# A change to a kernel

A Trainium2 kernel in raw Bass. Each change is traced through the code before it is run; then its result is given, and at the end why.

## The inputs

From the reference program:

~~~python
kernel_name = 'mk_macaron_d1_jaxref_r8_591c04'
~~~

The reference program's inputs, by name, type and shape:

~~~text
L0_attn_x: float32 [4, 512, 128]
L0_attn_Wa: float32 [128, 16]
L0_attn_ba: float32 [16]
L0_attn_We: float32 [128, 16]
L0_attn_be: float32 [16]
L0_attn_Wi: float32 [128, 128]
L0_attn_Wo: float32 [128, 128]
L0_attn_Wv: float32 [128, 128]
L0_attn_Wout: float32 [128, 128]
L0_attn_chi: float32 [16]
L0_attn_beta_p: float32 [16]
L0_attn_iv_p: float32 [16]
L0_attn_ov_p: float32 [16]
L0_ffn_gate_w: float32 [128, 8]
L0_ffn_Wg: float32 [8, 128, 256]
L0_ffn_Wu: float32 [8, 128, 256]
L0_ffn_Wd: float32 [8, 256, 128]
~~~

## The kernel

This version passes the check below. Parts that the changes do not touch are left out, as marked.

~~~python
import math
from contextlib import ExitStack
import concourse.bass as bass
from concourse import mybir
P = 128
F32 = mybir.dt.float32
F32R = mybir.dt.float32r
F16 = mybir.dt.float16
BF16 = mybir.dt.bfloat16
U32 = mybir.dt.uint32
I32 = mybir.dt.int32
ALU = mybir.AluOpType
# ... lines 13 to 17 left out
class Steps:
    def __init__(self, eng, sem, turn=0, per=0):
        self.eng, self.sem, self.before, self.n, self.per = eng, sem, turn * per, 0, per
    def did(self, ins):
        self.n += 1
        ins.then_inc(self.sem, 1)
    def settle(self):
        self.eng.wait_ge(self.sem, self.before + self.n)
    def end_turn(self):
        assert self.n == self.per, (self.n, self.per)
def macaron_block(nc, x_in, Wa, ba, We, be, Wi, Wo, Wv, Wout, chi, beta_p, iv_p, ov_p, gate_w, Wg, Wu, Wd, out):
    B, S, D = x_in.shape
    H = Wa.shape[1]
    DH = D // H
    E, _, I = Wg.shape
    K = max(1, int(S / E * 2))
    C = S // P
    CL = C // 2
    T = B * C
    BE = B * E
    MI = I // P
    G = 4
    HG = H // G
    PARTS = 4
    ROWS = PARTS * DH
    TILE = P // 2
    MAX_ROW = TILE - 1
    PAIRS = HG // 2
    VW = 32
    SCORE_SCALE = 1.0 / math.sqrt(DH)
    assert D == P and K == P and S == 512 and DH == 8 and H == 16 and MI == 2 and E == 8 and BE == 32
    with ExitStack() as ctx:
        def sb(name, shape, dt=F32):
            return ctx.enter_context(nc.sbuf_tensor(name, shape, dt))
        def sem(name):
            return ctx.enter_context(nc.semaphore(name))
# ... lines 54 to 60 stand in the diff
        gate_sb = sb("gate_sb", [P, E])
        wi_sb = sb("wi_sb", [P, D])
        wo_sb = sb("wo_sb", [P, D])
        wvae_sb = sb("wvae_sb", [P, D + 2 * H])
        bias_row = sb("bias_row", [P, D + 2 * H])
        wout_sb = sb("wout_sb", [P, D])
# ... lines 67 to 71 left out
        wd_sb = sb("wd_sb", [P, 2, MI, D])
        x = sb("x", [P, T, D])
        xn = sb("xn", [P, T, D])
        xn_hi = sb("xn_hi", [P, T, D], F16)
        xn_lo = sb("xn_lo", [P, T, D], F16)
        xnT = sb("xnT", [P, B, S])
        norm_eps = sb("norm_eps", [P, 1])
        stats = sb("stats", [P, T, 6])
        mean_var = sb("mean_var", [P, T, 2])
        std = sb("std", [P, T])
        rstd = sb("rstd", [P, T])
# ... lines 83 to 103 left out
        down_out = sb("down_out", [P, B * K])
        weighted = sb("weighted", [P, B, D])
        part_hi = sb("part_hi", [P, 2, 2, S], F32R)
        part_lo = sb("part_lo", [P, 2, 2, S], F32R)
        v_end, g_end = T * (D + 2 * H), T * (D + 4 * H)
        vae_and_gates = sb("vae_and_gates", [P, g_end + T * 2 * H])
        vae = vae_and_gates[:, 0:v_end].rearrange("p (t f) -> p t f", t=T)
# ... lines 111 to 129 left out
        combinedT = xnT
# ... lines 131 to 135 left out
        moeT = combined[:].rearrange("p (b c) d -> p b (c d)", b=B)
        w_rot = sb("w_rot", [P, D])
        hp = sb("hp", [P, 16])
        row_i = sb("row_i", [P, 2], I32)
        parts_dram = nc.dram_tensor("parts_dram", [2, B, H, DH, PARTS, S], F32, kind="Internal").ap()
        k_rows_dram = nc.dram_tensor("k_rows_dram", [TILE - ROWS, G * PAIRS * S], F32, kind="Internal").ap()
        ps = ctx.enter_context(nc.psum_tensor("ps", [P, 8, 512], F32))
        consts_made = sem("consts_made")
        pool_consts = sem("pool_consts")
        ident_made = sem("ident_made")
        eps_made = sem("eps_made")
        attention_consts = sem("attention_consts")
        ones_row_made, k_rows_stored, k_rows_filled = sem("ones_row_made"), sem("k_rows_stored"), sem("k_rows_filled")
        x_loaded = [sem(f"x_loaded{b}") for b in range(B)]
        gate_loaded = sem("gate_loaded")
        attn_weights_loaded = sem("attn_weights_loaded")
        out_stored = sem("out_stored")
        def by(n, name):
            return [sem(f"{name}{i}") for i in range(n)]
        dve_norm, var_ready, std_ready = by(3, "dve_norm"), by(3, "var_ready"), by(3, "std_ready")
        xn_ready, xn_turned, xnT_ready = by(3, "xn_ready"), by(3, "xn_turned"), by(3, "xnT_ready")
        pool_halves, halves_ready = by(2, "pool_halves"), by(2, "halves_ready")
        logits_ready, dve_route, shifted_ready = by(2, "logits_ready"), by(2, "dve_route"), by(2, "shifted_ready")
        exp_ready, affinity_ready, affinity_turned = by(2, "exp_ready"), by(2, "affinity_ready"), by(2, "affinity_turned")
        threshold_ready, threshold_turned = by(2, "threshold_ready"), by(2, "threshold_turned")
        marks_ready, marks_counted, pool_facts, facts_ready = (
            by(2, "marks_ready"), by(2, "marks_counted"), by(2, "pool_facts"), by(2, "facts_ready"))
        slot_ready = by(2, "slot_ready")
        pick_ready, gathered, picked_ready = by(2, "pick_ready"), by(2, "gathered"), by(2, "picked_ready")
        facts_gathered, slot_facts_ready = by(2, "facts_gathered"), by(2, "slot_facts_ready")
        expert_loaded = [by(2, f"expert_loaded{l}_") for l in range(2)]
        w_hi_ready, w_lo_ready = by(2, "w_hi_ready"), by(2, "w_lo_ready")
        gate_up_done, silu_ready = by(2, "gate_up_done"), by(2, "silu_ready")
        hidden_ready = by(2, "hidden_ready")
        down_done = by(2, "down_done")
        down_copied, down_turned = by(2, "down_copied"), by(2, "down_turned")
        weighted_ready = by(2, "weighted_ready")
        place_ready = by(2, "place_ready")
# ... lines 174 to 180 stand in the diff
        gate_exp_ready, gate_one_ready, gates_ready = sem("gate_exp_ready"), sem("gate_one_ready"), sem("gates_ready")
        swap_ready, wout_swapped, dve_rot, act_rot, rot_ready = (
            sem("swap_ready"), sem("wout_swapped"), sem("dve_rot"), sem("act_rot"), sem("rot_ready"))
        stacks_loaded, max_rows_loaded = by(G, "stacks_loaded"), by(G, "max_rows_loaded")
        max_scores_ready = sem("max_scores_ready")
        max_taken = sem("max_taken")
        max_turned, max_rows_ready = sem("max_turned"), sem("max_rows_ready")
        scores_ready = sem("scores_ready")
        probs_ready = sem("probs_ready")
        probs_used = sem("probs_used")
        values_ready = sem("values_ready")
        heads_copied = sem("heads_copied")
        heads_turned = sem("heads_turned")
        dve_heads = sem("dve_heads")
        heads_normed = sem("heads_normed")
        combined_turned, combinedT_ready = sem("combined_turned"), sem("combinedT_ready")
        attention_out, x_attended = sem("attention_out"), sem("x_attended")
# ... lines 198 to 202 left out
        MAX_UNITS = HG * C
        EXP_UNITS = C * HG
        STACK_DMAS = 2 * 2 * 16
        def ring_bank(step, u):
            return (MAX_UNITS * step + u) % RING
        def max_unit(u):
            return u // HG, (u + 1) % HG
        def ring_wait(n, step, u, first_step):
            return n * MAX_UNITS + (u + 1 + (RING - 1 if step == first_step and u == 0 else 0))
        TURN_BANK, OUT_BANK = (0, 0, 0, 4), (1, 1, 1, 5)
        HEADS_AT, TURN_AT = 3, 4
        NORM_AT = 9
        def after(i, o, per, more=0):
# ... lines 216 to 221 stand in the diff
            return ((2, 3), (0, 7))[b % 2]
        block = ctx.enter_context(nc.Block())
        @block.sync
        def _(sp):
            for b in range(B):
                sp.dma_start(x[:, b * C:(b + 1) * C, :], x_in[b].rearrange("(c p) d -> p c d", p=P)).then_inc(x_loaded[b], 16)
            sp.dma_start(gate_sb[:], gate_w).then_inc(gate_loaded, 16)
            def load_expert(l, e, u):
                sp.dma_start(w_gu[:, u:u + 1, 0, :], Wg.rearrange("e d i -> d e i")[:, bass.ds(e, 1), :]).then_inc(expert_loaded[l][u], 16)
                sp.dma_start(w_gu[:, u:u + 1, 1, :], Wu.rearrange("e d i -> d e i")[:, bass.ds(e, 1), :]).then_inc(expert_loaded[l][u], 16)
                sp.dma_start(wd_sb[:, u:u + 1], Wd.rearrange("e (m p) d -> p e m d", p=P)[:, bass.ds(e, 1)]).then_inc(expert_loaded[l][u], 16)
            load_expert(0, 0, 0)
            load_expert(0, 1, 1)
            for dst, src in ((wi_sb[:], Wi), (wo_sb[:], Wo), (wvae_sb[:, 0:D], Wv), (wvae_sb[:, D:D + H], Wa),
                             (wvae_sb[:, D + H:], We), (wout_sb[:], Wout),
                             (bias_row[:, D:D + H], ba.rearrange("(a h) -> a h", a=1).broadcast_to([P, H])),
                             (bias_row[:, D + H:], be.rearrange("(a h) -> a h", a=1).broadcast_to([P, H]))):
                sp.dma_start(dst, src).then_inc(attn_weights_loaded, 16)
            for n, param in enumerate((beta_p, iv_p, ov_p, chi)):
                each_row = param.rearrange("(h r a) -> h r a", r=1, a=1).broadcast_to([H, DH, 1])
                sp.dma_start(head_params[:, n:n + 1], each_row).then_inc(attn_weights_loaded, 16)
            sp.wait_ge(consts_made, 7)
            quarter_rows = k_rows_dram.rearrange("r (q n t) -> (r q) n t", q=4, t=S // 2)
            sp.dma_start(quarter_rows, zeros[:].bitcast(F32).unsqueeze(1).broadcast_to([P, 4, S // 2])).then_inc(k_rows_stored, 16)
# ... lines 246 to 252 stand in the diff
                        sp.wait_ge(down_done[l], 2 * i + (u - 1))
                        load_expert(l, 2 * i + u, u)
            load_experts(0)
            def store_parts(b):
                for half, (parts, ready, stored) in enumerate(((part_hi, qk_hi_ready, hi_stored), (part_lo, qk_lo_ready, lo_stored))):
                    for qk in range(2):
                        blocks = parts_dram[qk, b].rearrange("h d (m n) t -> m n (h d) t", m=2)
                        sp.wait_ge(ready, 2 * b + qk + 1)
                        twice = blocks[half] if qk == 0 else blocks[:, half]
                        sp.dma_start(twice.rearrange("n r t -> r n t"),
                                     parts[:, b % 2, qk, :].bitcast(F32).unsqueeze(1).broadcast_to([P, 2, S])).then_inc(stored[b % 2][qk], 16)
            def load_stacks(b, g):
                for qk, stack in enumerate((q_stack, k_stack)):
                    rows = parts_dram[qk].rearrange("b (g pp jj) d a t -> g jj b (d a) pp t", g=G, pp=PAIRS)
                    for jj in range(2):
                        sp.dma_start(stack[TILE * jj:TILE * jj + ROWS, g].bitcast(F32),
                                     rows[g, jj, bass.ds(b, 1)].squeeze(0)).then_inc(stacks_loaded[g], 16)
            def load_max_rows(n, g):
                sp.wait_ge(max_rows_ready, n + 1)
                for jj in range(2):
                    row = q_stack[TILE * jj + MAX_ROW:TILE * jj + TILE, g]
                    sp.dma_start(row.bitcast(F32).rearrange("r pp (c t) -> r (pp c) t", c=C),
                                 max_rows[2 * C * jj:2 * C * (jj + 1), g % 2, :].bitcast(F32)).then_inc(max_rows_loaded[g], 16)
            sp.wait_ge(k_rows_stored, 32)
            sp.wait_ge(gate_up_done[0], 2 * MI * E)
            for jj in range(2):
                sp.dma_start(k_stack[TILE * jj + ROWS:TILE * jj + TILE].bitcast(F32).rearrange("r g pp t -> r (g pp t)"),
                             k_rows_dram).then_inc(k_rows_filled, 16)
            store_parts(0)
            for qk in range(2):
                sp.wait_ge(hi_stored[0][qk], 16)
                sp.wait_ge(lo_stored[0][qk], 16)
# ... lines 285 to 292 left out
            for u in range(2):
                for qk in range(2):
                    sp.wait_ge(hi_stored[u][qk], 16 * B // 2)
                    sp.wait_ge(lo_stored[u][qk], 16 * B // 2)
            with sp.Fori(0, B - 1) as b:
                for step in range(1, G + 1):
                    n = b * G + step
                    sp.wait_ge(scores_ready, n * EXP_UNITS + 1)
                    load_stacks(b + 1, (step + 3) % G)
                    load_max_rows(n + 1, (step + 1) % G)
            for step in range(1, G - 1):
                load_max_rows((B - 1) * G + step + 1, step + 1)
            sp.wait_ge(down_done[0], E)
            load_expert(1, 0, 0)
# ... lines 307 to 313 stand in the diff
        def _(pool):
            for counter, start in head_starts:
                pool.sem_inc(counter, start)
            nc.gpsimd.memset(norm_eps[:], LN_EPS).then_inc(eps_made, 1)
            nc.gpsimd.memset(ident[:], 0.0).then_inc(pool_consts, 1)
            nc.gpsimd.memset(ones[:], 1.0).then_inc(pool_consts, 1)
            nc.gpsimd.memset(ones_row[:], 1.0).then_inc(ones_row_made, 1)
            pool.wait_ge(pool_consts, 1)
            nc.gpsimd.affine_select(out=ident[:], in_=ident[:], compare_op=ALU.not_equal, fill=1.0, base=0,
# ... lines 323 to 328 left out
            nc.gpsimd.iota(token_row[:], pattern=[[1, S]], base=0, channel_multiplier=0,
                           allow_small_or_imprecise_dtypes=True).then_inc(consts_made, 1)
            nc.gpsimd.iota(row_i[:, 0:1], pattern=[[0, 1]], base=0, channel_multiplier=1).then_inc(consts_made, 1)
            nc.gpsimd.memset(zeros[:], 0.0).then_inc(consts_made, 1)
# ... lines 333 to 336 left out
            def attention_constants():
                nc.gpsimd.memset(bias_row[:, 0:D], 0.0).then_inc(pool_consts, 1)
                nc.gpsimd.memset(v_ext[:], 0.0).then_inc(pool_consts, 1)
                pool.wait_ge(pool_consts, 4)
                nc.gpsimd.memset(v_ext[:, :, :, :, DH + 1:DH + 2], 1.0).then_inc(attention_consts, 1)
            def halves(l):
                for b in range(B):
                    t = slice(b * C, (b + 1) * C)
                    pool.wait_ge(xn_ready[2 * l], C * (b + 1))
                    nc.gpsimd.tensor_copy(xn_hi[:, t], xn[:, t]).then_inc(pool_halves[l], 1)
                    pool.wait_ge(pool_halves[l], b + 1)
                    nc.gpsimd.tensor_tensor(xn_lo[:, t], xn[:, t], xn_hi[:, t], ALU.subtract).then_inc(halves_ready[l], 1)
            def affinity_parts(l):
# ... lines 350 to 355 left out
                for n in range(3):
                    for cl in range(CL):
                        last = nc.gpsimd.tensor_copy(parts[:, cl, :, :, 2 + n], sources[n][:, cl])
                        last.then_inc(pool_facts[l] if n < 2 else facts_ready[l], 1)
# ... lines 360 to 381 left out
            pool.wait_ge(attention_consts, 1)
            pool.wait_ge(gates_ready, 2)
            def extend_values(b):
                for g in range(G):
# ... lines 386 to 390 left out
                    nc.gpsimd.tensor_tensor(v_ext[:, g, :, :, 0:DH], v, ex.broadcast_to([P, C, HG, DH]), ALU.mult).then_inc(values_ready, 1)
# ... lines 392 to 399 left out
        def _(act):
            def root(n, b):
                t = slice(b * C, (b + 1) * C)
                act.wait_ge(var_ready[n], C * (b + 1))
                nc.scalar.activation(std[:, t], mean_var[:, t, 1], ACT.Sqrt, bias=norm_eps[:]).then_inc(std_ready[n], 1)
            def copy_xnT(n, b):
                act.wait_ge(xn_turned[n], b + 1)
                nc.scalar.copy(xnT[:, b, :], ps[:, b, :]).then_inc(xnT_ready[n], 1)
# ... lines 408 to 413 left out
            def round_weights(l, i, o):
# ... lines 415 to 418 left out
                nc.scalar.copy(w_hi[:, u].rearrange("p k i -> p (k i)"), w_gu[:, u].rearrange("p k i -> p (k i)")).then_inc(w_hi_ready[l], 1)
# ... lines 420 to 428 left out
            def copy_picked(l, b, hf):
                act.wait_ge(gathered[l], B * hf + b + 1)
                for bank, picked in zip(pick_banks(b, hf), (picked_hi, picked_lo)):
                    nc.scalar.copy(picked[:, EH * hf:EH * hf + EH, b, :],
                                   ps[:, bank, :].rearrange("p (e s) -> p e s", e=EH)).then_inc(picked_ready[l], 1)
            def experts(l):
                def silus(i, o):
                    for m in range(MI):
                        act.wait_ge(gate_up_done[l], after(i, o, 2 * MI, 2 * m + 1))
                        act.wait_ge(hidden_ready[l], after(i, o, MI, m + 1))
# ... lines 439 to 445 stand in the diff
                copy_picked(l, 1, 1)
                silus(0, 1)
                copy_picked(l, 2, 1)
                copy_picked(l, 3, 1)
# ... lines 450 to 457 left out
                        round_weights(l, i, o + 1)
                copy_down(0, E - 2)
                silus(0, E - 1)
# ... lines 461 to 467 stand in the diff
                if b < B - 1:
                    root(0, b + 1)
                copy_xnT(0, b)
            route(0)
            experts(0)
            def copy_qk_hi(b):
                for qk in range(2):
# ... lines 475 to 497 stand in the diff
                act.wait_ge(probs_used, n * C + 2 * C)
                act.wait_ge(heads_turned, n + 1)
                nc.scalar.copy(heads_out[:, slot, :], ps[:, 6, :]).then_inc(heads_copied, 1)
# ... lines 501 to 518 left out
            for b in range(B - 1):
                root(2, b)
            copy_heads(B * G - 1, 1)
            copy_xnT(2, 0)
            copy_xnT(2, 1)
            root(2, B - 1)
            copy_xnT(2, 2)
# ... lines 526 to 547 stand in the diff
                dve.wait_ge(consts_made, 7)
                swapped = swap_rows[:].rearrange("p (h s q) -> p h s q", s=2, q=DH // 2)
                straight = ident[:].rearrange("p (h s q) -> p h s q", s=2, q=DH // 2)
                for s in range(2):
                    nc.vector.tensor_copy(swapped[:, :, s], straight[:, :, 1 - s]).then_inc(swap_ready, 1)
                steps.did(nc.vector.tensor_scalar(row_i[:, 1:2], row_i[:, 0:1], 4, None, ALU.bitwise_and))
                dve.wait_ge(act_rot, 2)
                steps.did(nc.vector.tensor_scalar(hp[:, 0:3], hp[:, 0:3], 1.0, None, ALU.add))
                steps.settle()
                steps.did(nc.vector.tensor_scalar(hp[:, 15:16], row_i[:, 1:2], -0.5, 1.0, ALU.mult, ALU.add))
                steps.did(nc.vector.reciprocal(hp[:, 4:7], hp[:, 0:3]))
                steps.settle()
                steps.did(nc.vector.tensor_scalar(hp[:, 8:9], hp[:, 4:5], -math.pi, math.pi / 2, ALU.mult, ALU.add))
                steps.settle()
                steps.did(nc.vector.scalar_tensor_tensor(out=hp[:, 7:8], in0=hp[:, 8:9], scalar=-1.0, in1=hp[:, 8:9],
                                                         op0=ALU.mult, op1=ALU.min))
                steps.settle()
                nc.vector.tensor_scalar(hp[:, 9:10], hp[:, 7:8], math.pi / 2, None, ALU.add).then_inc(rot_ready, 1)
            def rotation_rows(steps):
                steps.did(nc.vector.tensor_tensor(hp[:, 12:13], hp[:, 5:6], hp[:, 6:7], ALU.mult))
                steps.settle()
                steps.did(nc.vector.tensor_tensor(hp[:, 12:13], hp[:, 12:13], hp[:, 3:4], ALU.mult))
                steps.settle()
                dve.wait_ge(act_rot, 3)
                steps.did(nc.vector.tensor_tensor(hp[:, 13:14], hp[:, 12:13], hp[:, 10:11], ALU.mult))
                steps.did(nc.vector.tensor_tensor(hp[:, 14:15], hp[:, 12:13], hp[:, 11:12], ALU.mult))
# ... lines 574 to 578 left out
                nc.vector.scalar_tensor_tensor(out=w_rot[:], in0=ps[:, 7, 0:D], scalar=hp[:, 14:15], in1=w_rot[:],
                                               op0=ALU.mult, op1=ALU.add).then_inc(rot_ready, 1)
            def route(l):
# ... lines 582 to 587 left out
                nc.vector.tensor_tensor(sh, logits, top[:].unsqueeze(2).broadcast_to([P, T, E]), ALU.subtract).then_inc(shifted_ready[l], 1)
# ... lines 589 to 593 left out
                nc.vector.tensor_tensor(af, ex, rtotal[:].unsqueeze(2).broadcast_to([P, T, E]), ALU.mult).then_inc(affinity_ready[l], 1)
# ... lines 595 to 613 left out
                nc.vector.tensor_copy(threshold_row[:], threshold[:].broadcast_to([BE, P])).then_inc(threshold_ready[l], 1)
# ... lines 615 to 618 left out
                for kind, op in enumerate((ALU.is_gt, ALU.is_equal)):
                    for h in range(2):
                        nc.vector.tensor_tensor(marks[:, kind, CL * h:CL * h + CL], aff[:, :, h],
                                                ps[:, 6, 0:BE].unsqueeze(1).broadcast_to([P, CL, BE]), op).then_inc(marks_ready[l], 1)
# ... lines 623 to 635 left out
                nc.vector.scalar_tensor_tensor(out=slot[:], in0=slot_before[:], scalar=1.0, in1=taken[:],
                                               op0=ALU.add, op1=ALU.mult).then_inc(slot_ready[l], 1)
# ... lines 638 to 646 left out
            def read_facts(l, hf):
# ... lines 648 to 650 left out
                nc.vector.tensor_reduce(indexT[:, :, at], by_slot[:, :, at, 0:2], AX.X, ALU.add).then_inc(slot_facts_ready[l], 1)
                nc.vector.tensor_reduce(gateT[:, :, at], by_slot[:, :, at, 2:5], AX.X, ALU.add).then_inc(slot_facts_ready[l], 1)
            def experts(l):
# ... lines 654 to 665 left out
                def weigh(i, o, before=True):
# ... lines 667 to 670 left out
                    nc.vector.tensor_tensor(weighted[:], ps[:, 7, :].rearrange("p (b d) -> p b d", b=B),
                                            gateT[:, :, bass.ds(2 * i + o, 1)].broadcast_to([P, B, D]), ALU.mult).then_inc(weighted_ready[l], 1)
# ... lines 673 to 688 left out
                make_place(0, 1)
                with dve.Fori(0, E // 2 - 1) as i:
                    for o in (2, 3):
                        gate_times_up(i, o)
# ... lines 693 to 702 stand in the diff
                dve.wait_ge(max_scores_ready, n * MAX_UNITS + (u + 1))
                col = 2 * (j % 2) + j // 2
                nc.vector.tensor_reduce(neg_max[:, g, col, qt:qt + 1], ps[:, ring_bank(step, u), :], AX.X, ALU.max, negate=True).then_inc(max_taken, 1)
            def take_maxima(n, units):
                for u in units:
                    take_max(n, n, u)
            steps = Steps(dve, dve_norm[0])
            for b in range(B):
                dve.wait_ge(x_loaded[b], 16)
                norm_stats(0, b, steps)
                if b > 0:
                    norm_apply(0, b - 1, steps)
            norm_apply(0, B - 1, steps)
            route(0)
            experts(0)
            def split_qk_lo(b):
                for qk in range(2):
# ... lines 720 to 755 stand in the diff
            nc.vector.reciprocal(expression[:], gate_one[:, :, H:]).then_inc(gates_ready, 1)
            nc.vector.tensor_scalar(z_weight[:], gate_one[:, :, 0:H], SUM_EPS, None, ALU.mult).then_inc(gates_ready, 1)
            dve.wait_ge(gates_ready, 2)
            def norm_heads(b, g, steps, between=lambda: None):
# ... lines 760 to 763 left out
                steps.did(nc.vector.tensor_tensor(den_a[:], o[:, :, :, DH + 1], zw, ALU.mult))
                between()
                steps.settle()
                steps.did(nc.vector.tensor_tensor(den_b[:], o[:, :, :, DH], den_a[:], ALU.add))
                between()
                steps.settle()
                steps.did(nc.vector.reciprocal(den_r[:], den_b[:]))
# ... lines 771 to 773 left out
                nc.vector.tensor_tensor(dst, o[:, :, :, 0:DH], den_r[:].unsqueeze(3).broadcast_to([P, C, HG, DH]),
                                        ALU.mult).then_inc(heads_normed, 1)
            def attend(b, step, steps, has_max):
                n = b * G + step
                units = iter(range(MAX_UNITS) if has_max else ())
                def take(count):
                    for _ in range(count):
                        u = next(units, None)
                        if u is not None:
# ... lines 783 to 786 left out
                take(MAX_UNITS)
# ... lines 788 to 791 left out
                    attend(b, step, steps, True)
                steps.end_turn()
            def copy_combined(b):
                dve.wait_ge(combined_turned, b + 1)
# ... lines 796 to 801 stand in the diff
                norm_stats(2, b, norm_steps)
            steps = Steps(dve, dve_heads, B - 1, 3 * G)
            norm_steps = Steps(dve, dve_norm[2])
            attend(B - 1, 1, steps, True)
# ... lines 806 to 812 left out
            norm_heads(B - 1, 2, steps)
            norm_apply(2, 0, norm_steps)
            norm_heads(B - 1, 3, steps)
            copy_combined(3)
# ... lines 817 to 827 stand in the diff
                return slice(c * P, (c + 1) * P)
            def turn_xn(n, b):
                for c in range(C):
                    pe.wait_ge(xn_ready[n], C * b + c + 1)
                    last = nc.tensor.transpose(ps[:, b, chunk(c)], xn[:, C * b + c, :], ident[:])
                last.then_inc(xn_turned[n], 1)
            def logits(l, b):
                pe.wait_ge(xnT_ready[2 * l], b + 1)
                for c in range(C):
                    col = ((c % CL * 2 + c // CL) * B + b) * E
                    last = nc.tensor.matmul(ps[:, 4, col:col + E], xnT[:, b, chunk(c)], gate_sb[:], start=True, stop=True)
                last.then_inc(logits_ready[l], 1)
            def route(l):
                pe.wait_ge(affinity_ready[l], 1)
                for cl in range(CL):
                    last = nc.tensor.transpose(ps[0:2 * BE, 5, chunk(cl)], affinity[:, cl].rearrange("p h b e -> p (h b e)"), ident[:])
                last.then_inc(affinity_turned[l], 1)
                if l == 0:
                    pe.wait_ge(swap_ready, 2)
                    pe.wait_ge(attn_weights_loaded, 16 * 12)
                    nc.tensor.matmul(ps[:, 7, 0:D], swap_rows[:], wout_sb[:], start=True, stop=True).then_inc(wout_swapped, 1)
                pe.wait_ge(threshold_ready[l], 1)
                nc.tensor.transpose(ps[:, 6, 0:BE], threshold_row[:], ident[0:BE, 0:BE]).then_inc(threshold_turned[l], 1)
# ... lines 851 to 853 left out
                nc.tensor.matmul(before[:, :, 0:1], earlier[:], marks[:, :, 0:1], start=True, stop=True, skip_group_check=True)
                nc.tensor.matmul(before[:, :, 1:C + 1], ones[:], marks[:], start=True, stop=False, skip_group_check=True)
                nc.tensor.matmul(before[:, :, 1:C], earlier[:], marks[:, :, 1:C], start=False, stop=False, skip_group_check=True)
                for lag in range(2, C + 1):
                    last = nc.tensor.matmul(before[:, :, lag:C + 1], ones[:], marks[:, :, 0:C + 1 - lag], start=False, stop=lag == C, skip_group_check=True)
                last.then_inc(marks_counted[l], 1)
# ... lines 860 to 867 left out
            def gather(l, b, hf):
# ... lines 869 to 872 left out
                for c in range(C):
                    pe.wait_ge(pick_ready[l], B * C * hf + C * b + c + 1)
                    for bank, half in zip(pick_banks(b, hf), (xn_hi, xn_lo)):
                        last = nc.tensor.matmul(ps[:, bank, :], half[:, C * b + c, :], pick[:, b, c, EH * hf:EH * hf + EH, :],
                                                start=(c == 0), stop=(c == C - 1))
                last.then_inc(gathered[l], 1)
                if hf == 1 and b == 0:
                    pe.wait_ge(slot_facts_ready[l], 2)
                for e in range(EH * hf, EH * hf + EH):
                    col = 5 * (b * E + e)
                    for c in range(C):
                        last = nc.tensor.matmul(ps[:, 1, col:col + 5], pick[:, b, c, e, :], facts[:, c, b, e, :], start=(c == 0), stop=(c == C - 1))
                if b == B - 1:
                    last.then_inc(facts_gathered[l], 1)
            def experts(l):
                pe.wait_ge(picked_ready[l], 2 * B)
                def gate_up(i, o):
# ... lines 890 to 892 left out
                    def product(bank, k, cols):
                        nc.tensor.matmul(ps[:, bank, :], w_hi[:, u, k, cols], tokens_hi, start=True, stop=False)
                        nc.tensor.matmul(ps[:, bank, :], w_hi[:, u, k, cols], tokens_lo, start=False, stop=False)
                        nc.tensor.matmul(ps[:, bank, :], w_lo[:, u, k, cols], tokens_hi, start=False, stop=True).then_inc(gate_up_done[l], 1)
                    for m in range(MI):
                        cols = slice(m * P, (m + 1) * P)
                        if m == 1 and o > 0:
                            pe.wait_ge(down_copied[l], after(i, o, 1))
# ... lines 901 to 904 left out
                def down(i, o):
                    u = o % 2
                    pe.wait_ge(hidden_ready[l], after(i, o, MI, 2 * MI))
                    for m in range(MI):
                        last = nc.tensor.matmul(ps[:, 6, :], wd_sb[:, u, m, :], hidden[:, u, m, :], start=(m == 0), stop=(m == MI - 1))
                    last.then_inc(down_done[l], 1)
                def turn_down(i, o):
                    pe.wait_ge(down_copied[l], after(i, o, 1, 1))
                    pe.wait_ge(weighted_ready[l], after(i, o, 1, 1))
                    for b in range(B):
                        last = nc.tensor.transpose(ps[:, 7, chunk(b)], down_out[:, chunk(b)], ident[:])
                    last.then_inc(down_turned[l], 1)
                def scatter(i, o, final):
# ... lines 918 to 920 left out
                    for b in range(B):
                        nc.tensor.matmul(ps[:, b, :], wy_hi[:, u, b, :], place[:, u, b, :], start=False, stop=False, skip_group_check=True)
                        last = nc.tensor.matmul(ps[:, b, :], wy_lo[:, u, b, :], place[:, u, b, :], start=False, stop=final, skip_group_check=True)
                        if final:
                            last.then_inc(scattered[l], 1)
                    if not final:
                        last.then_inc(scatter_done[l], 1)
                gate_up(0, 0)
                gather(l, 0, 1)
                down(0, 0)
                gather(l, 1, 1)
                gate_up(0, 1)
                gather(l, 2, 1)
# ... lines 934 to 941 stand in the diff
                        down(i, o)
                        gate_up(i, o + 1)
                        turn_down(i, o)
                        scatter(i, o - 1, False)
# ... lines 946 to 950 left out
                for b in range(B):
                    pe.wait_ge(moeT_ready[l], b + 1)
                    for c in range(C):
                        last = nc.tensor.transpose(ps[:, 4 + b, chunk(c)], moeT[:, b, chunk(c)], ident[:])
                    last.then_inc(moe_turned[l], 1)
            pe.wait_ge(ident_made, 1)
            turn_xn(0, 0)
            pe.wait_ge(gate_loaded, 16)
            for b in range(1, B):
                turn_xn(0, b)
                logits(0, b - 1)
# ... lines 962 to 997 stand in the diff
                qt, j = max_unit(u)
                rows, pp = slice(TILE * (j % 2), TILE * (j % 2) + MAX_ROW), j // 2
                pe.wait_ge(max_taken, ring_wait(n, step, u, 3))
                nc.tensor.matmul(ps[:, ring_bank(step, u), :], q_stack[rows, g, pp, chunk(qt)], k_stack[rows, g, pp, :],
                                 start=True, stop=True).then_inc(max_scores_ready, 1)
            def turn_max(n, g, normed):
                pe.wait_ge(max_taken, n * MAX_UNITS + (MAX_UNITS + RING))
                if normed is not None:
                    pe.wait_ge(heads_normed, normed)
                of_heads = neg_max[:, g].rearrange("p h c -> p (h c)")
                nc.tensor.transpose(ps[0:HG * C, 7, 0:P], of_heads, ident[:]).then_inc(max_turned, 1)
            def scores(n, step, u):
                g, c, j = step % G, u // HG, u % HG
                pe.wait_ge(probs_ready, ring_wait(n, step, u, 1))
                rows, pp = slice(TILE * (j % 2), TILE * (j % 2) + TILE), j // 2
                nc.tensor.matmul(ps[:, RING + ring_bank(step, u), :], k_stack[rows, g, pp, chunk(c)], q_stack[rows, g, pp, :],
                                 start=True, stop=True).then_inc(scores_ready, 1)
            def products(n, g, c):
# ... lines 1016 to 1019 left out
                for j in range(HG):
                    last = nc.tensor.matmul(ps[32 * j:32 * j + 32, 6, :], v_ext[:, g, c, j, :], probs[:, c, j, :],
                                            start=(c == 0), stop=(c == C - 1))
                last.then_inc(probs_used, 1)
            def turn_heads(n, g, rows):
                pe.wait_ge(heads_copied, n + 2)
                pe.wait_ge(max_rows_ready, rows)
                pe.wait_ge(heads_normed, n + 1)
                for qt in range(C):
                    last = nc.tensor.transpose(ps[:, 7, chunk(qt)], heads_out[:, g % 2, chunk(qt)], ident[:])
                last.then_inc(heads_turned, 1)
# ... lines 1031 to 1062 left out
            pe.wait_ge(xnT_ready[1], B)
            pe.wait_ge(k_rows_filled, 32)
            first_maxima(0, range(RING))
            project_qk(3)
            first_maxima(0, range(RING, MAX_UNITS))
            pe.wait_ge(vae_ready, 2 * 3)
            turn_max(0, 0, None)
            first_maxima(1, range(MAX_UNITS // 2))
            project_vae(3)
            first_maxima(1, range(MAX_UNITS // 2, MAX_UNITS))
            pe.wait_ge(vae_ready, 2 * B)
            pe.wait_ge(qk_lo_ready, 2 * B)
            attend(0, 0, first=True)
# ... lines 1076 to 1078 left out
            def turn_combined(b):
                pe.wait_ge(heads_normed, G * (b + 1) + 1)
                if 0 < b < B - 1:
                    pe.wait_ge(combinedT_ready, b)
                for c in range(C):
# ... lines 1084 to 1094 stand in the diff
            products(B * G - 1, G - 1, C - 1)
            turn_heads(B * G - 1, G - 1, B * G)
            turn_xn(2, 0)
            turn_combined(3)
            project_out(3)
            turn_xn(2, 1)
            pe.wait_ge(x_attended, B)
            logits(1, 0)
            turn_xn(2, 2)
            logits(1, 1)
            turn_xn(2, 3)
# ... lines 1106 to 1131 left out
~~~

## The check

Each version is built for the chip and then run in the instruction-level simulator with its race detector on. The run must end, and the outputs must be finite and agree with the reference within bounds. A version can fail by a data race, a semaphore race, a deadlock, NaN or inf, wrong values, a read of memory that it has not written, or a refusal by the build. The simulator fills memory that was never written with NaN and refuses most reads of bytes that still belong to an earlier tile. The race detector takes semaphore waits and drains, with what follows from them, as order. Queue order serves between TensorE's matmuls and transposes, except in the row-tile case below; on another engine it does not order a compute instruction's write after an earlier compute instruction's read, whatever the distance. It also counts as data races, when nothing orders them, two engines on one PSUM bank and 32-partition quadrant, reads included; two matmuls from different row tiles of one tiling mode into one bank and quadrant; and two Pool instructions in which different Q7 cores both read or both write the same 16 partitions, the cores being counted from each operand's start partition. A wait on an engine's compute instruction covers its earlier compute instructions. Most reads of SBUF or PSUM bytes last written under another tensor's name are refused, padding included.

## Change 1, to the kernel above

~~~diff
--- before.py
+++ after.py
@@ -54,7 +54,7 @@
         ident = sb("ident", [P, P])
         zeros = sb("zeros", [P, S], F16)
         token_row = sb("token_row", [P, S])
-        ones_row = sb("ones_row", [1, 64])
+        ones_row = sb("ones_row", [1, P])
         slot_row = sb("slot_row", [P, K], F16)
         earlier = sb("earlier", [P, P], F16)
         ones = sb("ones", [P, P], F16)
@@ -174,7 +174,8 @@
         scatter_ready = by(2, "scatter_ready")
         scatter_done = by(2, "scatter_done")
         scattered, moeT_ready = by(2, "scattered"), by(2, "moeT_ready")
-        moe_turned, x_added = by(2, "moe_turned"), by(2, "x_added")
+        moe_turned, x_copied = by(2, "moe_turned"), by(2, "x_copied")
+        out_rows_ready = sem("out_rows_ready")
         qk_projected, qk_hi_ready, qk_lo_ready = sem("qk_projected"), sem("qk_hi_ready"), sem("qk_lo_ready")
         hi_stored, lo_stored = ([by(2, f"{name}_stored{u}_") for u in range(2)] for name in ("hi", "lo"))
         vae_projected, vae_ready = sem("vae_projected"), sem("vae_ready")
@@ -216,6 +217,9 @@
             return i * (2 * per) + (per * o + more)
         EH = E // 2
         WARM_UP = 8
+        SUM_BANK = 4
+        QK_BANKS = ((0, 4), (1, 5), (4, 5), (4, 5))
+        VAE_BANKS = ((2, 6), (3, 7), (3, 6), (6, 7))
         def pick_banks(b, hf):
             if hf == 0:
                 return ((2, 3), (4, 5), (6, 7))[b % 3]
@@ -246,7 +250,7 @@
             sp.wait_ge(k_rows_stored, 16)
             sp.wait_ge(ones_row_made, 1)
             sp.dma_start(k_rows_dram[TILE - ROWS - 1:TILE - ROWS].rearrange("r (a t) -> r a t", t=64),
-                         ones_row[:].unsqueeze(1).broadcast_to([1, G * PAIRS * S // 64, 64])).then_inc(k_rows_stored, 16)
+                         ones_row[:, 0:64].unsqueeze(1).broadcast_to([1, G * PAIRS * S // 64, 64])).then_inc(k_rows_stored, 16)
             def load_experts(l):
                 with sp.Fori(1, E // 2) as i:
                     for u in range(2):
@@ -307,7 +311,10 @@
             load_expert(1, 1, 1)
             load_experts(1)
             for b in range(B):
-                sp.wait_ge(x_added[1], b + 1)
+                if b < B - 1:
+                    sp.wait_ge(out_rows_ready, b + 1)
+                else:
+                    sp.wait_ge(x_copied[1], 1)
                 sp.dma_start(out[b].rearrange("(c p) d -> p c d", p=P), x[:, b * C:(b + 1) * C, :]).then_inc(out_stored, 16)
             sp.wait_ge(out_stored, 16 * B)
         @block.gpsimd
@@ -439,7 +446,7 @@
                         nc.scalar.activation(silu[:, m, :], ps[:, 4 + 2 * m, :], ACT.Silu).then_inc(silu_ready[l], 1)
                 def copy_down(i, o):
                     act.wait_ge(down_done[l], after(i, o, 1, 1))
-                    nc.scalar.copy(down_out[:], ps[:, 6, :]).then_inc(down_copied[l], 1)
+                    nc.scalar.mul(down_out[:], ps[:, 6, :], 0.5).then_inc(down_copied[l], 1)
                 silus(0, 0)
                 copy_picked(l, 0, 1)
                 copy_down(0, 0)
@@ -461,7 +468,7 @@
                 copy_down(0, E - 1)
                 for b in range(B):
                     act.wait_ge(scattered[l], b + 1)
-                    nc.scalar.mul(moeT[:, b, :], ps[:, b, :], 0.5).then_inc(moeT_ready[l], 1)
+                    nc.scalar.copy(moeT[:, b, :], ps[:, b, :]).then_inc(moeT_ready[l], 1)
             act.wait_ge(eps_made, 1)
             root(0, 0)
             for b in range(B):
@@ -475,23 +482,42 @@
                     act.wait_ge(qk_projected, 2 * b + qk + 1)
                     if b >= 2:
                         act.wait_ge(hi_stored[b % 2][qk], 16 * (b // 2))
-                    nc.scalar.copy(part_hi[:, b % 2, qk, :], ps[:, 4 + qk, :]).then_inc(qk_hi_ready, 1)
+                    nc.scalar.copy(part_hi[:, b % 2, qk, :], ps[:, QK_BANKS[b][qk], :]).then_inc(qk_hi_ready, 1)
             def copy_max_rows(n, slot):
                 act.wait_ge(max_turned, n + 1)
                 nc.scalar.copy(max_rows[:, slot, :], ps[0:HG * C, 7, 0:P]).then_inc(max_rows_ready, 1)
+            def copy_x(l, b):
+                act.wait_ge(moe_turned[l], b + 1)
+                if l == 0:
+                    act.wait_ge(xn_ready[1], C * (b + 1))
+                nc.scalar.copy(x[:, b * C:(b + 1) * C, :].rearrange("p c d -> p (c d)"), ps[:, SUM_BANK + b, :]).then_inc(x_copied[l], 1)
+            def copy_vae(b):
+                for w in range(2):
+                    n = 2 * b + w
+                    act.wait_ge(vae_projected, n + 1)
+                    nc.scalar.copy(vae[:, 2 * n:2 * n + 2, :], ps[:, VAE_BANKS[b][w], 0:2 * (D + 2 * H)].rearrange("p (t f) -> p t f", t=2)
+                                   ).then_inc(vae_ready, 1)
             root(1, 0)
+            copy_x(0, 0)
             copy_xnT(1, 0)
             root(1, 1)
+            root(1, 2)
             copy_qk_hi(0)
-            root(1, 2)
+            copy_x(0, 1)
             copy_xnT(1, 1)
+            root(1, 3)
+            copy_x(0, 2)
+            copy_qk_hi(1)
             copy_xnT(1, 2)
-            root(1, 3)
-            copy_qk_hi(1)
+            copy_x(0, 3)
             copy_xnT(1, 3)
+            copy_vae(0)
             copy_qk_hi(2)
+            copy_vae(1)
+            copy_vae(2)
             copy_qk_hi(3)
             copy_max_rows(0, 0)
+            copy_vae(3)
             act.wait_ge(vae_ready, T // 2)
             nc.scalar.activation(gate_exp, vae[:, :, D:], ACT.Exp, scale=-1.0).then_inc(gate_exp_ready, 1)
             def copy_heads(n, slot):
@@ -526,22 +552,25 @@
             copy_xnT(2, 3)
             route(1)
             experts(1)
+            copy_x(1, B - 1)
         @block.vector
         def _(dve):
-            def norm_stats(n, b, steps):
+            def norm_stats(n, b, steps, bank=None):
                 tiles = range(b * C, (b + 1) * C)
                 for t in tiles:
-                    steps.did(nc.vector.bn_stats(out=stats[:, t, :], in_=x[:, t, :]))
+                    rows = x[:, t, :] if bank is None else ps[:, bank, D * (t % C):D * (t % C) + D]
+                    steps.did(nc.vector.bn_stats(out=stats[:, t, :], in_=rows))
                 steps.settle()
                 for t in tiles:
                     nc.vector.bn_aggr(out=mean_var[:, t, :], in_=stats[:, t, :]).then_inc(var_ready[n], 1)
-            def norm_apply(n, b, steps):
+            def norm_apply(n, b, steps, bank=None):
                 t0 = slice(b * C, (b + 1) * C)
                 dve.wait_ge(std_ready[n], b + 1)
                 steps.did(nc.vector.reciprocal(rstd[:, t0], std[:, t0]))
                 steps.settle()
                 for t in range(b * C, (b + 1) * C):
-                    nc.vector.tensor_scalar(xn[:, t, :], x[:, t, :], mean_var[:, t, 0:1], rstd[:, t:t + 1],
+                    rows = x[:, t, :] if bank is None else ps[:, bank, D * (t % C):D * (t % C) + D]
+                    nc.vector.tensor_scalar(xn[:, t, :], rows, mean_var[:, t, 0:1], rstd[:, t:t + 1],
                                             ALU.subtract, ALU.mult).then_inc(xn_ready[n], 1)
             def rotation_angles(steps):
                 dve.wait_ge(ident_made, 1)
@@ -693,10 +722,9 @@
                         weigh(i, o - 1)
                         make_place(i, o)
                 weigh(0, E - 1)
-            def add_moe(l, b):
-                dve.wait_ge(moe_turned[l], b + 1)
-                xs = x[:, b * C:(b + 1) * C, :].rearrange("p c d -> p (c d)")
-                nc.vector.tensor_tensor(xs, xs, ps[:, 4 + b, :], ALU.add).then_inc(x_added[l], 1)
+            def copy_out_rows(b):
+                dve.wait_ge(moe_turned[1], b + 1)
+                nc.vector.tensor_copy(x[:, b * C:(b + 1) * C, :].rearrange("p c d -> p (c d)"), ps[:, SUM_BANK + b, :]).then_inc(out_rows_ready, 1)
             def take_max(n, step, u):
                 g = step % G
                 qt, j = max_unit(u)
@@ -720,36 +748,26 @@
                     dve.wait_ge(qk_hi_ready, 2 * b + qk + 1)
                     if b >= 2:
                         dve.wait_ge(lo_stored[b % 2][qk], 16 * (b // 2))
-                    nc.vector.tensor_tensor(part_lo[:, b % 2, qk, :], ps[:, 4 + qk, :], part_hi[:, b % 2, qk, :].bitcast(F32),
+                    nc.vector.tensor_tensor(part_lo[:, b % 2, qk, :], ps[:, QK_BANKS[b][qk], :], part_hi[:, b % 2, qk, :].bitcast(F32),
                                             ALU.subtract).then_inc(qk_lo_ready, 1)
-            def add_bias(b):
-                for w in range(2):
-                    n = 2 * b + w
-                    dve.wait_ge(vae_projected, n + 1)
-                    nc.vector.tensor_tensor(vae[:, 2 * n:2 * n + 2, :], ps[:, 6 + w, 0:2 * (D + 2 * H)].rearrange("p (t f) -> p t f", t=2),
-                                            bias_row[:].unsqueeze(1).broadcast_to([P, 2, D + 2 * H]), ALU.add).then_inc(vae_ready, 1)
             steps = Steps(dve, dve_norm[1])
-            add_moe(0, 0)
-            for b in range(B):
-                dve.wait_ge(x_added[0], b + 1)
-                norm_stats(1, b, steps)
-                if b < B - 1:
-                    add_moe(0, b + 1)
-                    norm_apply(1, b, steps)
-                if b == B - 2:
-                    split_qk_lo(0)
-            norm_apply(1, B - 1, steps)
-            dve.wait_ge(attention_consts, 1)
-            add_bias(0)
+            def stats_of_sum(b):
+                dve.wait_ge(moe_turned[0], b + 1)
+                norm_stats(1, b, steps, SUM_BANK + b)
+            stats_of_sum(0)
+            norm_apply(1, 0, steps, SUM_BANK)
+            stats_of_sum(1)
+            stats_of_sum(2)
+            norm_apply(1, 1, steps, SUM_BANK + 1)
+            split_qk_lo(0)
+            stats_of_sum(3)
+            norm_apply(1, 2, steps, SUM_BANK + 2)
+            norm_apply(1, 3, steps, SUM_BANK + 3)
             split_qk_lo(1)
-            add_bias(1)
             split_qk_lo(2)
-            add_bias(2)
             take_maxima(0, range(MAX_UNITS))
             split_qk_lo(3)
-            take_maxima(1, range(MAX_UNITS // 2))
-            add_bias(3)
-            take_maxima(1, range(MAX_UNITS // 2, MAX_UNITS))
+            take_maxima(1, range(MAX_UNITS))
             dve.wait_ge(gate_exp_ready, 1)
             nc.vector.tensor_scalar(gate_one, gate_exp, 1.0, None, ALU.add).then_inc(gate_one_ready, 1)
             dve.wait_ge(gate_one_ready, 1)
@@ -796,6 +814,9 @@
                 nc.vector.tensor_copy(combinedT[:, b, :], ps[:, TURN_BANK[b], :]).then_inc(combinedT_ready, 1)
             def add_attention(b):
                 dve.wait_ge(attention_out, b + 1)
+                if b == B - 1:
+                    norm_stats(2, b, norm_steps, OUT_BANK[b])
+                    return
                 xs = x[:, b * C:(b + 1) * C, :].rearrange("p c d -> p (c d)")
                 nc.vector.tensor_tensor(xs, xs, ps[:, OUT_BANK[b], :], ALU.add).then_inc(x_attended, 1)
                 dve.wait_ge(x_attended, b + 1)
@@ -817,11 +838,12 @@
             norm_apply(2, 1, norm_steps)
             add_attention(3)
             norm_apply(2, 2, norm_steps)
-            norm_apply(2, 3, norm_steps)
+            norm_apply(2, 3, norm_steps, OUT_BANK[3])
+            nc.vector.tensor_copy(x[:, 3 * C:, :].rearrange("p c d -> p (c d)"), ps[:, OUT_BANK[3], :]).then_inc(x_attended, 1)
             route(1)
             experts(1)
-            for b in range(B):
-                add_moe(1, b)
+            for b in range(B - 1):
+                copy_out_rows(b)
         @block.tensor
         def _(pe):
             def chunk(c):
@@ -934,8 +956,12 @@
                 gather(l, 3, 1)
                 pe.wait_ge(slot_facts_ready[l], 4)
                 pe.wait_ge(picked_ready[l], 4 * B)
+                if l == 1:
+                    pe.wait_ge(x_attended, B)
                 for b in range(B):
-                    nc.tensor.matmul(ps[:, b, :], zeros[:, 0:P], zeros[:], start=True, stop=True)
+                    for c in range(C):
+                        nc.tensor.matmul(ps[:, b, chunk(c)], x[:, C * b + c, :], ident[:], is_transpose=True,
+                                         start=c == 0, stop=True, skip_group_check=True)
                 turn_down(0, 0)
                 with pe.Fori(0, E // 2 - 1) as i:
                     for o in (1, 2):
@@ -962,36 +988,44 @@
             logits(0, B - 1)
             route(0)
             experts(0)
+            def sum_bank_free(b):
+                pe.wait_ge(xn_ready[1], C * (b + 1))
+                pe.wait_ge(x_copied[0], b + 1)
             def project_qk(b):
                 pe.wait_ge(xnT_ready[1], b + 1)
-                if b == 0:
-                    pe.wait_ge(x_added[0], 2)
+                if b < 2:
+                    sum_bank_free(b)
+                if b == 2:
+                    pe.wait_ge(qk_lo_ready, 4)
                 for qk, w in enumerate((wi_sb, wo_sb)):
-                    if b > 0:
-                        pe.wait_ge(qk_lo_ready, 2 * (b - 1) + qk + 1)
-                    nc.tensor.matmul(ps[:, 4 + qk, :], w[:], xnT[:, b, :], start=True, stop=True).then_inc(qk_projected, 1)
+                    if b == 3:
+                        pe.wait_ge(qk_lo_ready, 4 + qk + 1)
+                    nc.tensor.matmul(ps[:, QK_BANKS[b][qk], :], w[:], xnT[:, b, :], start=True, stop=True).then_inc(qk_projected, 1)
             def project_vae(b):
-                pe.wait_ge(xnT_ready[1], b + 1)
-                if b == 0:
-                    pe.wait_ge(x_added[0], B)
+                pe.wait_ge(xnT_ready[1], (3, 4, 4, 4)[b])
+                if b < 2:
+                    sum_bank_free(2 + b)
+                if b > 1:
+                    pe.wait_ge(vae_ready, 2 * b)
                 for w in range(2):
-                    if b > 0:
-                        pe.wait_ge(vae_ready, 2 * (b - 1) + w + 1)
                     if b == 3 and w == 1:
                         pe.wait_ge(max_rows_ready, 1)
                     for c in range(2):
-                        f = slice(c * (D + 2 * H), (c + 1) * (D + 2 * H))
-                        last = nc.tensor.matmul(ps[:, 6 + w, f], xnT[:, b, chunk(2 * w + c)], wvae_sb[:], start=True, stop=True)
+                        first = c * (D + 2 * H)
+                        nc.tensor.matmul(ps[:, VAE_BANKS[b][w], first:first + D + 2 * H], xnT[:, b, chunk(2 * w + c)], wvae_sb[:],
+                                         start=True, stop=True, skip_group_check=True)
+                        last = nc.tensor.matmul(ps[:, VAE_BANKS[b][w], first + D:first + D + 2 * H], ones_row[:], bias_row[0:1, D:],
+                                                start=False, stop=True, skip_group_check=True)
                     last.then_inc(vae_projected, 1)
             turn_xn(1, 0)
             project_qk(0)
             turn_xn(1, 1)
+            project_qk(1)
             turn_xn(1, 2)
+            turn_xn(1, 3)
             project_vae(0)
-            project_qk(1)
+            project_qk(2)
             project_vae(1)
-            turn_xn(1, 3)
-            project_qk(2)
             project_vae(2)
             def max_scores(n, step, u):
                 g = step % G
@@ -1084,11 +1118,15 @@
                     last = nc.tensor.transpose(ps[:, TURN_BANK[b], chunk(c)], combined[:, C * b + c, :], ident[:])
                 last.then_inc(combined_turned, 1)
             def project_out(b):
+                if b == B - 1:
+                    nc.tensor.matmul(ps[:, OUT_BANK[b], :], ident[:], x[:, b * C:(b + 1) * C, :].rearrange("p c d -> p (c d)"),
+                                     start=True, stop=True, skip_group_check=True)
                 pe.wait_ge(combinedT_ready, b + 1)
                 if 0 < b < B - 1:
                     pe.wait_ge(x_attended, b)
                 for c in range(C):
-                    last = nc.tensor.matmul(ps[:, OUT_BANK[b], chunk(c)], combinedT[:, b, chunk(c)], w_rot[:], start=True, stop=True)
+                    last = nc.tensor.matmul(ps[:, OUT_BANK[b], chunk(c)], combinedT[:, b, chunk(c)], w_rot[:], start=b < B - 1, stop=True,
+                                            skip_group_check=b == B - 1)
                 last.then_inc(attention_out, 1)
             for step in range(1, G):
                 attend(B - 1, step, last_batch=True)
~~~

### Trace

1. The diff in order.
- `ones_row` grows from [1,64] to [1,P]; its store now slices `ones_row[:, 0:64]`.
- `x_added` goes; `x_copied` (2) and `out_rows_ready` (1) come. Constants `SUM_BANK`, `QK_BANKS`, `VAE_BANKS` are added.
- SP's output loop waits on the new counters.
- ACT: the 0.5 moves from the `moeT` copy to `down_out`; `copy_x` and `copy_vae` are added; the projection phase is reordered; `copy_x(1, 3)` ends the queue.
- DVE: `norm_stats` and `norm_apply` can read PSUM; `add_moe` and `add_bias` go; `copy_out_rows` comes; the batch 3 tail reads bank 5.
- PE: the zero matmuls on banks 0-3 become transposes of x; the projections change banks and waits, the bias becomes a K=1 matmul, and `project_out(3)` adds x through `ident`.

2. Values of the residual. Transposes of x give `x^T` in bank b. For c=0, `start` clears the bank's bits and sets columns 0-127; c=1..3 find clear bits and overwrite. The Trainium skill's PSUM page says an fp32 transpose sets its bits; the no-accumulate, bit-clearing behaviour is that of 1- and 2-byte transposes, and x is F32. Scatter matmuls with `start=False` then add. `down_out` carries 0.5, so the bank holds `x^T + 0.5*moe`, `moeT` copies it, and transposing yields the new x in bank 4+b. The factor appears once per layer. Operands are `x[:, t, :]` stationary and `ident` moving, `out = in.T @ identity`.

3. Who wrote x before those transposes? Layer 0: DVE waits `x_loaded[b]`, and PE waited `xn_ready[0]` from later DVE work, so the loads precede. Layer 1: `pe.wait_ge(x_attended, B)`; the counter takes three adds plus the final batch 3 copy, 4 in all.

4. Attention entry on DVE and ACT. `stats_of_sum(b)` waits `moe_turned[0]` b+1 and reads bank 4+b. Could ACT's `copy_x(0,b)` read that bank while DVE does? It waits `xn_ready[1]` at 4(b+1), the last `norm_apply` of batch b, so DVE has left. `copy_x` overwrites x after the PE transposes and the first-norm DVE reads, both behind `moe_turned`. For the reuse of `stats`, `mean_var`, `rstd` and `xn`, the older reads reach `moe_turned` through `var_ready`, `xn_ready` and the PE waits. A VectorE input from PSUM is legal; each instruction has one tensor input there.

5. Banks on PE, by trips.
- `turn_xn(1,0)` uses bank 0. `project_qk(0)` uses 0 and 4: `xnT_ready` 1 frees bank 0, `sum_bank_free(0)` (xn_ready 4, x_copied 1) frees 4.
- `project_qk(1)`: banks 1 and 5, with 8 and 2.
- `project_vae(0)`: banks 2 and 6; `xnT_ready` 3, then 12 and 3.
- `project_qk(2)`: banks 4 and 5 after `qk_lo_ready` 4, which follows both ACT and DVE reads of batches 0 and 1.
- `project_vae(1)`: banks 3 and 7; `xnT_ready` 4, then 16 and 4.
- `project_vae(2)`: banks 3 and 6 after `vae_ready` 4, so n=0..3 are copied.
- `project_qk(3)` waits 5 then 6. `project_vae(3)` waits `vae_ready` 6 for bank 6 and `max_rows_ready` 1 for bank 7.

RING's value is on a left-out line. The early maxima fall on low banks; the waits `qk_lo_ready` 4 and `vae_ready` 4 already freed 0, 1, 2 and 3, and `qk_projected` data of batch 3 sits in 4 and 5. `attend(0,0)` follows `vae_ready` 8 and `qk_lo_ready` 8.

6. Deadlock in the new order? ACT: `root(1,0)`, `copy_x(0,0)` needs `norm_apply(1,0)`, already next on DVE. `root(1,1)` and `root(1,2)` need stats 1 and 2, which DVE does before `norm_apply(1,1)`. `copy_qk_hi(0)` needs `project_qk(0)`, whose needs (x_copied 1, xnT 1) are met. DVE's `split_qk_lo(0)` then frees `stats_of_sum(3)` for `root(1,3)`. `copy_qk_hi(1)` needs x_copied 2: done. `copy_x(0,2)` and `copy_x(0,3)` need only DVE applies. `copy_vae(0)` needs x_copied 3; `copy_qk_hi(2)` needs `split_qk_lo(1)`; `copy_vae(1)` needs x_copied 4, done earlier; `copy_vae(2)` needs vae_ready 4. `copy_max_rows(0,0)` needs vae_ready 6, done. `copy_vae(3)` needs `project_vae(3)`, which needs that row copy. SP lines 285-292 are left out; the store waits around them keep their names. No cycle appears.

7. Reuse of `part_hi`: ACT writes slot 0 for b=2 after `qk_projected` 5, behind `qk_lo_ready` 4, so DVE's read is over; slot 1 likewise for b=3.

8. The bias. The two-part accumulation: `wvae_sb` with start, then `ones_row` by `bias_row[0:1, D:]` onto columns first+128..first+159 with set bits. Trip c=1 clears the bits but not c=0's finished data. 320 columns fit a bank. The value columns had bias zero, so nothing is lost. `bias_row` comes by DMA behind `attn_weights_loaded` 192 (8+4 DMAs), awaited in `route(0)`. Is `ones_row` ordered? PE waits `swap_ready` 2; DVE set it after `consts_made` 7, and Pool's consts include instructions after the memset. Closed.

Does K=1 make a different row tile from K=128? The check names different tiles of one tiling mode; a full-height matmul and a 32-row one are not two tiles of one mode, and they share row group 0. The Trainium skill does not say more on mixing, so a small risk remains.

9. Removed `dve.wait_ge(attention_consts, 1)` guarded the bias memset, no longer read by anyone. `extend_values` keeps Pool's own wait. `vae_ready` still totals 8 = T//2, and ACT waits for it before Exp.

10. Tail of attention. `project_out(3)` writes bank 5 before its `combinedT_ready` wait. Are score reads there over? `turn_heads(15)` precedes it and waits `heads_copied`, an ACT copy behind the last `probs_used`, itself behind the exponentials. x batch 3 was settled by PE's wait on x_copied 4. Accumulation: the full-bank `ident` matmul starts, then chunks add. DVE reads bank 5 after `attention_out` 4, and copies x after its norm; PE's read of x is covered by that wait.

Does PE's early wait on `x_attended` 4 lock up? It follows `turn_xn(2,1)`. ACT reaches `root(2,3)` after `copy_xnT(2,1)`, which that turn feeds; then DVE applies batch 3 and copies. It proceeds. Bank 5 is next written in `route(1)`, after the wait.

11. Output. DVE copies banks 4-6, ACT bank 7; both wait `moe_turned[1]`. Earlier reads of x lie behind it. SP waits `out_rows_ready` 1..3 and `x_copied[1]` 1: each has one incrementing engine. SBUF grows 256 bytes and one semaphore is added, both small.

12. Weighing: no fault was traced. The riskiest access is ACT's `copy_x` reading the bank that DVE normalizes from, closed by `act.wait_ge(xn_ready[1], C * (b + 1))`; next is the K=1 bias matmul. The forecast is that the version will pass.

Verdict before the run: it passes the check (chance of passing: 83 in 100).

### Result

The version passed the check. It also gave the right result on a Trainium2 chip.

## Why change 1 passed

A near version failed with a data race:

~~~text
PsumBankConflict: PSUM bank conflict (core 0): DVE READ(ps) and the earlier Activation READ(ps) both use PSUM bank 4, partitions 0-31, and nothing orders them: the earlier instruction is Activation instruction #66 and engine DVE is only synchronized with Activation instructions through #65.
Prior Instruction I-757 : ACT TensorCopy wait:S[moe_turned0]>=1 out=[dt.float32@x_set:[[2048, 128], [1, 512]]] in=[dt.float32@ps_set+2048:[[4096, 128], [1, 512]]]  update:S[x_copied0]++1
[cut]
~~~

From that version to this one (the hunks that bear on the fault; 5 others are left out):

~~~diff
--- before.py
+++ after.py
@@ -489,4 +489,6 @@
             def copy_x(l, b):
                 act.wait_ge(moe_turned[l], b + 1)
+                if l == 0:
+                    act.wait_ge(xn_ready[1], C * (b + 1))
                 nc.scalar.copy(x[:, b * C:(b + 1) * C, :].rearrange("p c d -> p (c d)"), ps[:, SUM_BANK + b, :]).then_inc(x_copied[l], 1)
             def copy_vae(b):
~~~

The easiest break is `copy_x(0, b)`: ACT reads PSUM bank 4+b while DVE reads the same bank for the second norm. DVE reads it twice, in `norm_stats` (after `moe_turned[0]`) and in `norm_apply`, which waits for `std_ready[1]` from ACT's `root(1, b)`. The passing version adds `act.wait_ge(xn_ready[1], C * (b + 1))`, whose count is reached only at the fourth `tensor_scalar` of batch b, so both DVE reads are over.

The near version had only `act.wait_ge(moe_turned[l], b + 1)`. Its message names I-757, which raises `x_copied0`, with input at `ps_set+2048`: 4 × 512 elements, bank 4, so `copy_x(0, 0)`, Activation #66. DVE knew ACT only through #65, likely `root(1, 0)`; the DVE read is then likely `norm_apply` of batch 0, which waits for that root and nothing later.

The deciding rule is in the stated check and in the Trainium skill's PSUM page: two engines on one bank and 32-partition quadrant conflict, reads included. In layer 1 no such wait is needed: `copy_x(1, B - 1)` takes bank 7 while `copy_out_rows` takes banks 4 to 6. That the wait alone repairs the near version was not run.

The trace in hindsight. Step 4 decided it: `xn_ready[1]` at 4(b+1) puts `copy_x` behind both DVE reads, and the near run shows that race without the wait.

Step 5 is false in "already freed 0, 1, 2 and 3": `vae_ready` 4 covers n=0 to 3, but `project_vae(2)` then writes bank 3 again as n=4. It does no harm: scores use `RING + ring_bank`, and with banks 6 and 7 used for heads and turns RING is likely at most 3, so maxima stay in banks 0 to 2; RING's value is left out.

Step 8's doubt over the K=1 bias matmul is settled: no conflict was reported, and the chip's result was right. Step 10 leans on product and exponential lines that are left out.

To carry over. When a PSUM read moves to a second engine, check that it is ordered with the first engine's reads of that bank, not just behind the producer's semaphore, because two engines' reads on one bank and quadrant also conflict when nothing orders them.
